# Routed window attention and MLP block, then two sign-weight convolutions with batch norm

A Trainium2 kernel in raw Bass, and a series of changes to it. Each change is traced through the code, then its result is given.

Each image is first taken through a positional convolution, a layer norm, window attention over the four best-matching windows, a local 5x5 convolution, an MLP and a first 3x3 convolution with sign weights. A second pass over pairs of images applies batch norm, ReLU and the second sign convolution, and a third pass adds the residual and stores the result. The tensor engine runs all matrix products into eight PSUM banks. The scalar engine runs the activations, the vector engine the arithmetic and statistics, gpsimd gathers the chosen values into `vsel`, and sync moves the data. The passes reuse slices of `arena`, and counted semaphores in `S` order the engines, with `key_off` handing the window offsets to registers.

## The inputs

The reference program's inputs, by name, type and shape:

~~~text
x: float32 [16, 128, 56, 56]
L0_conv_pos_w: float32 [128, 1, 3, 3]
L0_conv_pos_b: float32 [128]
L0_conv_ln1_g: float32 [128]
L0_conv_ln1_b: float32 [128]
L0_conv_qkv_w: float32 [128, 384]
L0_conv_qkv_b: float32 [384]
L0_conv_lepe_w: float32 [128, 1, 5, 5]
L0_conv_lepe_b: float32 [128]
L0_conv_wo_w: float32 [128, 128]
L0_conv_wo_b: float32 [128]
L0_conv_ln2_g: float32 [128]
L0_conv_ln2_b: float32 [128]
L0_conv_mlp_w1: float32 [128, 384]
L0_conv_mlp_b1: float32 [384]
L0_conv_mlp_w2: float32 [384, 128]
L0_conv_mlp_b2: float32 [128]
L1_conv_w1: float32 [128, 128, 3, 3]
L1_conv_gamma1: float32 [128]
L1_conv_beta1: float32 [128]
L1_conv_w2: float32 [128, 128, 3, 3]
L1_conv_gamma2: float32 [128]
L1_conv_beta2: float32 [128]
~~~

## The kernel

This version passes the check below.

~~~python
from contextlib import ExitStack
import numpy as np
import concourse.bass as bass
from concourse import mybir
F32 = mybir.dt.float32
F32R = mybir.dt.float32r
U32 = mybir.dt.uint32
ALU = mybir.AluOpType
ACT = mybir.ActivationFunctionType
AX = mybir.AxisListType
P = 128
H = W = 56
PIX = H * W
NWIN = 7
WIN = 8
WPIX = WIN * WIN
NW = NWIN * NWIN
STRIP = WIN * W
HEADS, HD = 4, 32
TOPK = 4
KEYS = TOPK * WPIX
PAIR = 2 * WPIX
HID = 3
SCALE = float(P) ** -0.5
LN_EPS = 1e-6
BN_EPS = 1e-5
LT = 112
NLT = PIX // LT
LPS = STRIP // LT
SHIFTS = [(0, 0), (0, 2), (0, 3), (1, 0)]
PLACES = [(0, 0), (0, 1), (1, 0), (1, 2), (2, 1), (3, 0), (3, 2), (4, 1)]
NS, NP = len(SHIFTS), len(PLACES)
VW = W + 4
VROWS = H + 6
RLEN = (WIN + 4) * VW
CW = W + 2
TAPS3 = [(dy, dx) for dy in (-1, 0, 1) for dx in (-1, 0, 1)]
VEC = {}
_n = 0
for _name, _k in [("pos_w", 9), ("pos_b", 1), ("ln1_g", 1), ("ln1_b", 1), ("qkv_b", 3), ("lepe_b", 1),
                  ("wo_b", 1), ("ln2_g", 1), ("ln2_b", 1), ("mlp_b1", HID), ("mlp_b2", 1), ("gamma1", 1),
                  ("beta1", 1), ("gamma2", 1), ("beta2", 1), ("lepe_taps", HEADS * NP)]:
    VEC[_name] = _n
    _n += _k
NVEC = _n
def lepe_cover():
    taken, out = set(), []
    for ty, tx in PLACES:
        row = []
        for sy, sx in SHIFTS:
            tap = (ty + sy, tx + sx)
            new = tap[0] < 5 and tap[1] < 5 and tap not in taken
            if new:
                taken.add(tap)
            row.append(tap if new else None)
        out.append(row)
    assert len(taken) == 25
    return out
def build(nc, x, vec, wqkv, wo, w1, w2, cw1, cw2, eye, centre, eye4, out, nb, dump=None):
    x3_dram = nc.dram_tensor("x3_scratch", [nb, P, PIX], F32).ap()
    y1_dram = nc.dram_tensor("y1_scratch", [nb, P, PIX], F32).ap()
    y2_dram = nc.dram_tensor("y2_scratch", [nb, P, PIX], F32).ap()
    with ExitStack() as ctx:
        def sb(name, shape, dt=F32):
            return ctx.enter_context(nc.sbuf_tensor(name, shape, dt))
        def sem(name):
            return ctx.enter_context(nc.semaphore(name))
        ps = ctx.enter_context(nc.psum_tensor("ps", [P, 8, 512], F32))
        vec_sb = sb("vec_sb", [P, NVEC])
        eye_sb = sb("eye_sb", [P, P])
        centre_sb = sb("centre_sb", [P, P])
        eye4_sb = sb("eye4_sb", [P, HD])
        mean_col = sb("mean_col", [P, 1])
        eps_col = sb("eps_col", [P, 2])
        wqkv_sb = sb("wqkv_sb", [P, 3 * P])
        wo_sb = sb("wo_sb", [P, P])
        w1_sb = sb("w1_sb", [P, HID * P])
        w2_sb = sb("w2_sb", [P, HID, P])
        cw_sign = sb("cw_sign", [P, 9, P], F32R)
        lepe_sb = sb("lepe_sb", [P, HEADS * NP, HD])
        bias = sb("bias", [P, 10])
        bq, bk, bv = (bias[:, i:i + 1] for i in range(3))
        bh = [bias[:, 3 + c:4 + c] for c in range(HID)]
        b_lepe = bias[:, 6:7]
        pos_centre = bias[:, 7:8]
        def v_(name, i=0):
            return vec_sb[:, VEC[name] + i:VEC[name] + i + 1]
        arena = sb("arena", [P, 6 * PIX])
        xin = arena[:, 0:PIX]
        x1 = arena[:, PIX:2 * PIX]
        x2 = arena[:, 2 * PIX:3 * PIX]
        xc = arena[:, 3 * PIX:4 * PIX]
        xhat = arena[:, 4 * PIX:5 * PIX]
        k_sb = arena[:, 5 * PIX:6 * PIX]
        q_sb = sb("q_sb", [P, 2, NWIN, HEADS, WPIX])
        vpad = sb("vpad", [P, VROWS * VW])
        shifted = sb("shifted", [P, 2, HEADS, RLEN])
        hid = shifted[:, :, 0:2, :].rearrange("p a g n -> p a (g n)")[:, :, 0:HID * STRIP].rearrange(
            "p a (c n) -> p a c n", c=HID)
        sq = hid[:, :, 0, :]
        vt = sb("vt", [P, NW * P])
        vsel = sb("vsel", [P, 2, 2, P])
        probs = sb("probs", [P, 2, 2, KEYS])
        probs_t = sb("probs_t", [P, 4 * P])
        neg_max = sb("neg_max", [P, 2, 2])
        row_sum = sb("row_sum", [P, 2, 2])
        row_inv = sb("row_inv", [P, 2, 2])
        lp = probs[:, :, :, :].rearrange("p a b k -> p a (b k)")[:, :, 0:STRIP]
        ln_small = sb("ln_small", [LT, 2, NLT])
        rstd_t = sb("rstd_t", [NLT, LT])
        win_sum = sb("win_sum", [P, NW])
        qk_win = sb("qk_win", [P, 2, NW])
        logits = sb("logits", [NW, NW])
        top8 = sb("top8", [NW, 8])
        top_i = sb("top_i", [NW, 8], U32)
        top_off = sb("top_off", [NW, TOPK], U32)
        key_off = sb("key_off", [1, NW * TOPK], U32)
        hi = sb("hi", [P, CW * CW], F32R)
        lo = sb("lo", [P, CW * CW], F32R)
        stats = sb("stats", [P, nb * NWIN, 6])
        bn_sb = sb("bn_sb", [P, 6])
        def img(t, s):
            return t[:, s * STRIP:(s + 1) * STRIP].rearrange("p (r x c) -> p r x c", r=WIN, c=WIN)
        def win(t, s):
            return t[:, s * STRIP:(s + 1) * STRIP].rearrange("p (x r c) -> p r x c", r=WIN, c=WIN)
        def inner(t, s):
            return t[:, :].rearrange("p (h w) -> p h w", w=CW)[:, 1 + WIN * s:1 + WIN * (s + 1), 1:1 + W]
        def rows(t, s):
            return t[:, s * STRIP:(s + 1) * STRIP].rearrange("p (r w) -> p r w", w=W)
        S = {n: sem(n) for n in (
            "setup_loaded", "setup_dve", "setup_pe", "x_loaded", "pos_done",
            "centred", "centred_copied", "squares", "variances", "eps_added", "roots", "rstd", "rstd_turned",
            "rstd_rows", "rstd_spread", "normed",
            "k_made", "v_made", "vt_made", "k_kept", "v_kept", "vt_kept",
            "win_sums", "win_qk_made", "win_qk_kept", "logits_made", "logits_kept", "top_values", "top_found",
            "offsets", "offsets_placed",
            "q_made", "q_kept", "scores_made", "max_found", "exp_done", "inv_done", "probs_scaled",
            "probs_turned", "turned_kept", "v_chosen", "mixed", "mixed_kept",
            "shifted0", "shifted1", "lepe_made", "lepe_kept", "projected", "x2_done",
            "hidden_made", "hidden_kept", "mlp_made", "x3_done", "hi_done", "lo_done",
            "conv_made", "conv_kept", "conv_stats", "x3_stored", "y1_stored",
            "b_loaded0", "b_loaded1", "relu_done", "b_hi", "b_lo", "b_made", "b_kept", "b_stats", "b_stored0",
            "b_stored1", "bn_dve", "bn_act", "c_loaded0", "c_loaded1", "c_sum", "c_relu", "c_stored0",
            "c_stored1", "pad_zero", "signs2_loaded", "held")}
        ns = len(SHIFTS) * HEADS * 16
        SLOT_STRIPS = (4, 3)
        block = ctx.enter_context(nc.Block())
        def hold(e, which, value):
            e.wait_ge(which, value)
            e.sem_inc(S["held"], 1)
        def image_loop(e, body):
            if nb > 1:
                with e.Fori(0, nb - 1) as b:
                    body(b, False)
            body(nb - 1, True)
        def window_rows(e, step):
            with e.Fori(0, NWIN // 2) as t:
                for half in range(2):
                    for j in range(NWIN):
                        step(2 * t + half, half, j, False)
            for j in range(NWIN):
                step(NWIN - 1, 0, j, True)
        @block.sync
        def _(e):
            loads = [(vec_sb, vec), (eye_sb, eye), (centre_sb, centre), (eye4_sb, eye4), (wqkv_sb, wqkv),
                     (wo_sb, wo), (w1_sb, w1)]
            for dst, src in loads:
                e.dma_start(dst[:, :], src).then_inc(S["setup_loaded"], 16)
            e.dma_start(w2_sb[:, :, :], w2.rearrange("(c p) n -> p c n", p=P)).then_inc(S["setup_loaded"], 16)
            e.dma_start(xhat[:, 0:9 * P], cw1).then_inc(S["setup_loaded"], 16)
            e.dma_start(xin, x[0]).then_inc(S["x_loaded"], 16)
            def image(b, last):
                if not last:
                    e.wait_ge(S["pos_done"], b * 9 + 9)
                    e.dma_start(xin, x[bass.ds(b + 1, 1)].rearrange("a p n -> (a p) n")).then_inc(S["x_loaded"], 16)
                e.wait_ge(S["offsets"], b + 1)
                e.dma_start(key_off[0:1, :], top_off[:, :]).then_inc(S["offsets_placed"], 16)
                e.wait_ge(S["v_kept"], b * NWIN + NWIN)
                for s in range(NWIN):
                    if s >= 2:
                        e.wait_ge(S["lepe_made"], b * NWIN + s - 1)
                    for k, (sy, sx) in enumerate(SHIFTS):
                        for g in range(HEADS):
                            at = WIN * s * VW + sy * VW + sx
                            e.dma_start(shifted[HD * k:HD * k + HD, s % 2, g, :],
                                        vpad[HD * g:HD * g + HD, at:at + RLEN]).then_inc(S[f"shifted{s % 2}"], 16)
                e.wait_ge(S["x3_done"], b * NWIN + NWIN)
                e.dma_start(x3_dram[bass.ds(b, 1)].rearrange("a p n -> (a p) n"), x2).then_inc(S["x3_stored"], 16)
                e.wait_ge(S["conv_kept"], b * NWIN + NWIN)
                e.dma_start(y1_dram[bass.ds(b, 1)].rearrange("a p n -> (a p) n"), xc).then_inc(S["y1_stored"], 16)
            image_loop(e, image)
            def part_b(b, i):
                yin, yout = arena[:, i * PIX:(i + 1) * PIX], arena[:, (2 + i) * PIX:(3 + i) * PIX]
                return yin, yout
            e.wait_ge(S["hidden_made"], 3 * NWIN * nb)
            e.dma_start(xhat[:, 0:9 * P], cw2).then_inc(S["signs2_loaded"], 16)
            e.wait_ge(S["y1_stored"], 16 * nb)
            e.wait_ge(S["x3_stored"], 16 * nb)
            for i in range(2):
                e.dma_start(arena[:, i * PIX:(i + 1) * PIX], y1_dram[i]).then_inc(S[f"b_loaded{i}"], 16)
            half = nb // 2
            def store_b(t, i):
                e.wait_ge(S["b_kept"], t * 2 * NWIN + (i + 1) * NWIN)
                e.dma_start(y2_dram[bass.ds(t * 2 + i, 1)].rearrange("a p n -> (a p) n"),
                            arena[:, (2 + i) * PIX:(3 + i) * PIX]).then_inc(S[f"b_stored{i}"], 16)
            def load_b(t, i):
                e.wait_ge(S["b_lo"], t * 2 * NWIN + (i + 1) * NWIN)
                e.dma_start(arena[:, i * PIX:(i + 1) * PIX],
                            y1_dram[bass.ds(t * 2 + i + 2, 1)].rearrange("a p n -> (a p) n")
                            ).then_inc(S[f"b_loaded{i}"], 16)
            if half > 1:
                with e.Fori(0, half - 1) as t:
                    for i in range(2):
                        load_b(t, i)
                        store_b(t, i)
            for i in range(2):
                store_b(half - 1, i)
            for i in range(2):
                e.wait_ge(S[f"b_stored{i}"], 16 * half)
            e.wait_ge(S["b_stats"], NWIN * nb)
            def load_c(t, i):
                e.dma_start(arena[:, 2 * i * PIX:(2 * i + 1) * PIX],
                            y2_dram[bass.ds(t * 2 + i, 1)].rearrange("a p n -> (a p) n")).then_inc(S[f"c_loaded{i}"], 16)
                e.dma_start(arena[:, (2 * i + 1) * PIX:(2 * i + 2) * PIX],
                            x3_dram[bass.ds(t * 2 + i, 1)].rearrange("a p n -> (a p) n")).then_inc(S[f"c_loaded{i}"], 16)
            def store_c(t, i):
                e.wait_ge(S["c_relu"], t * 2 + i + 1)
                e.dma_start(out[bass.ds(t * 2 + i, 1)].rearrange("a p n -> (a p) n"),
                            arena[:, 2 * i * PIX:(2 * i + 1) * PIX]).then_inc(S[f"c_stored{i}"], 16)
            for i in range(2):
                load_c(0, i)
            if half > 1:
                with e.Fori(0, half - 1) as t:
                    for i in range(2):
                        store_c(t, i)
                        e.wait_ge(S[f"c_stored{i}"], 16 * t + 16)
                        load_c(t + 1, i)
            for i in range(2):
                store_c(half - 1, i)
            for i in range(2):
                e.wait_ge(S[f"c_stored{i}"], 16 * half)
        @block.tensor
        def _(e):
            e.wait_ge(S["setup_loaded"], 144)
            for c in range(3):
                e.matmul(ps[:, 0, c:c + 1], wqkv_sb[:, c * P:(c + 1) * P], v_("ln1_b"), start=True, stop=True)
            for c in range(HID):
                mm = e.matmul(ps[:, 0, 3 + c:4 + c], w1_sb[:, c * P:(c + 1) * P], v_("ln2_b"), start=True, stop=True)
            mm.then_inc(S["setup_pe"], 1)
            def layer_norm(b, n, src):
                lb, off = 2 * NWIN, n * NWIN
                for s in range(NWIN):
                    if s >= 3:
                        e.wait_ge(S["squares"], b * lb + off + s - 2)
                    mm = e.matmul(ps[:, 5 + s % 3, 0:STRIP], centre_sb[:, :], src[:, s * STRIP:(s + 1) * STRIP],
                                  start=True, stop=True)
                    mm.then_inc(S["centred"], 1)
                    if s:
                        var_cols(b, n, s - 1)
                var_cols(b, n, NWIN - 1)
                e.wait_ge(S["rstd"], b * 2 + n + 1)
                e.transpose(ps[0:NLT, 1, 0:LT], ln_small[:, 0, :], eye_sb[0:LT, 0:LT]).then_inc(S["rstd_turned"], 1)
                e.wait_ge(S["rstd_rows"], b * 2 + n + 1)
                for s in range(NWIN):
                    if s >= 2:
                        e.wait_ge(S["normed"], b * lb + off + s - 1)
                    for i in range(LPS):
                        k = LPS * s + i
                        mm = e.matmul(ps[:, 3 + s % 2, i * LT:(i + 1) * LT],
                                      eye_sb[0:NLT, k:k + 1].to_broadcast([NLT, P]), rstd_t[:, :],
                                      start=True, stop=True)
                    mm.then_inc(S["rstd_spread"], 1)
            def var_cols(b, n, s):
                e.wait_ge(S["squares"], b * 2 * NWIN + n * NWIN + s + 1)
                for i in range(LPS):
                    k = LPS * s + i
                    mm = e.matmul(ps[0:LT, 2, k:k + 1], sq[:, s % 2, i * LT:(i + 1) * LT], mean_col[:, :],
                                  start=True, stop=True)
                mm.then_inc(S["variances"], 1)
            def q_project(b, r):
                e.matmul(ps[:, 5, 0:STRIP], wqkv_sb[:, 0:P],
                         xhat[:, bass.ds(r * STRIP, STRIP)], start=True, stop=True).then_inc(S["q_made"], 1)
            regs = [e.alloc_register(f"pe_key{i}") for i in range(TOPK)]
            def scores(b, w, half, j, queries=None):
                e.load(regs, key_off[0:1, bass.ds(w * TOPK, TOPK)])
                at = [e.snap(r, min_val=0, max_val=(NW - 1) * WPIX) for r in regs]
                if queries is not None:
                    e.wait_ge(S["q_kept"], queries)
                for p in range(2):
                    for i in range(TOPK):
                        mm = e.matmul(ps[:, (half * NWIN + j) % 2, p * KEYS + i * WPIX:p * KEYS + (i + 1) * WPIX],
                                      q_sb[:, half, j, 2 * p:2 * p + 2, :].rearrange("p h q -> p (h q)"),
                                      k_sb[:, bass.ds(at[i], WPIX)], start=True, stop=True)
                mm.then_inc(S["scores_made"], 1)
            def image(b, last):
                e.wait_ge(S["pos_done"], b * 9 + 9)
                layer_norm(b, 0, x1)
                e.wait_ge(S["normed"], b * 2 * NWIN + NWIN)
                for s in range(NWIN):
                    xs = xhat[:, s * STRIP:(s + 1) * STRIP]
                    e.wait_ge(S["k_kept"], b * NWIN + s)
                    e.matmul(ps[:, 6, 0:STRIP], wqkv_sb[:, P:2 * P], xs, start=True, stop=True).then_inc(S["k_made"], 1)
                    e.wait_ge(S["v_kept"], b * NWIN + s)
                    e.matmul(ps[:, 7, 0:STRIP], wqkv_sb[:, 2 * P:3 * P], xs, start=True, stop=True).then_inc(S["v_made"], 1)
                    e.wait_ge(S["vt_kept"], b * 2 * NWIN + 2 * s)
                    for j in range(NWIN):
                        w = xhat[:, s * STRIP + j * WPIX:s * STRIP + (j + 1) * WPIX]
                        for o in (0, WPIX):
                            mm = e.matmul(ps[o:o + WPIX, j // 4, (j % 4) * P:(j % 4 + 1) * P], w,
                                          wqkv_sb[:, 2 * P:3 * P], start=True, stop=True)
                    mm.then_inc(S["vt_made"], 1)
                e.wait_ge(S["win_sums"], b + 1)
                e.matmul(ps[:, 2, 0:NW], wqkv_sb[:, 0:P], win_sum[:, :], start=True, stop=True)
                e.matmul(ps[:, 2, NW:2 * NW], wqkv_sb[:, P:2 * P], win_sum[:, :], start=True,
                         stop=True).then_inc(S["win_qk_made"], 1)
                e.wait_ge(S["win_qk_kept"], b * 2 + 2)
                e.matmul(ps[0:NW, 2, 128:128 + NW], qk_win[:, 0, :], qk_win[:, 1, :], start=True,
                         stop=True).then_inc(S["logits_made"], 1)
                q_project(b, 0)
                e.wait_ge(S["k_kept"], b * NWIN + NWIN)
                e.wait_ge(S["vt_kept"], b * 2 * NWIN + 2 * NWIN)
                e.wait_ge(S["logits_kept"], b + 1)
                hold(e, S["offsets_placed"], b * 16 + 16)
                scores(b, 0, 0, 0, b * 4 * NWIN + 4)
                scores(b, 1, 0, 1)
                def step(r, half, j, tail):
                    n = b * NW + r * NWIN + j
                    slot = (half * NWIN + j) % 2
                    e.wait_ge(S["probs_scaled"], n * 2 + 2)
                    for p in range(2):
                        for f in range(2):
                            mm = e.transpose(ps[:, 2, (2 * p + f) * P:(2 * p + f + 1) * P],
                                             probs[:, slot, p, f * P:(f + 1) * P], eye_sb[:, :])
                    mm.then_inc(S["probs_turned"], 1)
                    if j == 2 and not tail:
                        e.wait_ge(S["q_kept"], b * 4 * NWIN + r * 4 + 4)
                        q_project(b, r + 1)
                    if j < NWIN - 2:
                        scores(b, r * NWIN + j + 2, half, j + 2)
                    elif not tail:
                        scores(b, r * NWIN + j + 2, 1 - half, j + 2 - NWIN,
                               b * 4 * NWIN + r * 4 + 8 if j == NWIN - 2 else None)
                    e.wait_ge(S["turned_kept"], n + 1)
                    e.wait_ge(S["v_chosen"], n * 4 + 4)
                    if j == 0:
                        e.wait_ge(S["mixed_kept"], b * NWIN + r + 1)
                    for f in range(2):
                        for h in range(HEADS):
                            mm = e.matmul(ps[HD * h:HD * h + HD, 3 + half, j * WPIX:(j + 1) * WPIX],
                                          vsel[:, slot, f, HD * h:HD * h + HD],
                                          probs_t[:, (2 * (h // 2) + f) * P + (h % 2) * WPIX:
                                                  (2 * (h // 2) + f) * P + (h % 2 + 1) * WPIX],
                                          start=(f == 0), stop=(f == 1))
                    mm.then_inc(S["mixed"], 1)
                window_rows(e, step)
                def lepe(s):
                    if s == 0:
                        e.wait_ge(S["v_kept"], b * NWIN + NWIN)
                    e.wait_ge(S[f"shifted{s % 2}"], (b * SLOT_STRIPS[s % 2] + s // 2 + 1) * ns)
                    if s >= 2:
                        e.wait_ge(S["lepe_kept"], b * NWIN + s - 1)
                    for t, (ty, tx) in enumerate(PLACES):
                        for g in range(HEADS):
                            src = shifted[:, s % 2, g, :].rearrange("p (h w) -> p h w", w=VW)
                            mm = e.matmul(ps[HD * g:HD * g + HD, 6 + s % 2, 0:STRIP],
                                          lepe_sb[:, g * NP + t, :], src[:, ty:ty + WIN, tx:tx + W],
                                          start=(t == 0), stop=(t == NP - 1))
                    mm.then_inc(S["lepe_made"], 1)
                lepe(0)
                e.wait_ge(S["mixed_kept"], b * NWIN + NWIN + 2)
                for s in range(NWIN):
                    if s + 1 < NWIN:
                        lepe(s + 1)
                    if s >= 2:
                        e.wait_ge(S["x2_done"], b * NWIN + s - 1)
                    e.wait_ge(S["lepe_kept"], b * NWIN + s + 1)
                    e.matmul(ps[:, s % 2, 0:STRIP], wo_sb[:, :], win(xc, s), start=True, stop=False)
                    e.matmul(ps[:, s % 2, 0:STRIP], wo_sb[:, :], lp[:, s % 2, :], start=False,
                             stop=True).then_inc(S["projected"], 1)
                e.wait_ge(S["x2_done"], b * NWIN + NWIN)
                layer_norm(b, 1, x2)
                def hidden(s):
                    if s == 0:
                        e.wait_ge(S["normed"], b * 2 * NWIN + 2 * NWIN)
                    else:
                        e.wait_ge(S["hidden_kept"], b * 3 * NWIN + 3 * s)
                    for c in range(HID):
                        e.matmul(ps[:, 5 + c, 0:STRIP], w1_sb[:, c * P:(c + 1) * P],
                                 xhat[:, s * STRIP:(s + 1) * STRIP], start=True, stop=True).then_inc(S["hidden_made"], 1)
                hidden(0)
                for s in range(NWIN):
                    if s + 1 < NWIN:
                        hidden(s + 1)
                    e.wait_ge(S["hidden_kept"], b * 3 * NWIN + 3 * s + 3)
                    if s >= 2:
                        e.wait_ge(S["x3_done"], b * NWIN + s - 1)
                    for c in range(HID):
                        mm = e.matmul(ps[:, s % 2, 0:STRIP], w2_sb[:, c, :], hid[:, s % 2, c, :],
                                      start=(c == 0), stop=(c == HID - 1))
                    mm.then_inc(S["mlp_made"], 1)
                binary_conv(b, cw_sign, S["hi_done"], S["lo_done"], S["conv_kept"], S["conv_made"])
            def binary_conv(b, signs, hi_done, lo_done, kept, made):
                for s in range(NWIN):
                    have = min(s + 2, NWIN)
                    e.wait_ge(hi_done, b * NWIN + have)
                    e.wait_ge(lo_done, b * NWIN + have)
                    if s >= 2:
                        e.wait_ge(kept, b * NWIN + s - 1)
                    else:
                        e.wait_ge(kept, b * NWIN)
                    for t, (dy, dx) in enumerate(TAPS3):
                        for part in (hi, lo):
                            src = part[:, :].rearrange("p (h w) -> p h w", w=CW)
                            mm = e.matmul(ps[:, 3 + s % 2, 0:STRIP], signs[:, t, :],
                                          src[:, WIN * s + 1 + dy:WIN * s + 1 + dy + WIN, 1 + dx:1 + dx + W],
                                          start=(t == 0 and part is hi), stop=(t == 8 and part is lo))
                    mm.then_inc(made, 1)
            image_loop(e, image)
            e.sem_inc(S["b_made"], NWIN)
            e.wait_ge(S["setup_dve"], 12)
            with e.Fori(0, nb) as b:
                binary_conv(b, cw_sign, S["b_hi"], S["b_lo"], S["b_kept"], S["b_made"])
        @block.scalar
        def _(e):
            def layer_norm(b, n):
                lb, off = 2 * NWIN, n * NWIN
                if n == 0:
                    e.wait_ge(S["y1_stored"], b * 16)
                    e.wait_ge(S["conv_stats"], b * NWIN)
                for s in range(NWIN):
                    e.wait_ge(S["centred"], b * lb + off + s + 1)
                    e.activation(xc[:, s * STRIP:(s + 1) * STRIP], ps[:, 5 + s % 3, 0:STRIP], ACT.Copy
                                 ).then_inc(S["centred_copied"], 1)
                    if s >= 2:
                        e.wait_ge(S["variances"], b * lb + off + s - 1)
                    e.activation(sq[:, s % 2, :], ps[:, 5 + s % 3, 0:STRIP], ACT.Square).then_inc(S["squares"], 1)
                e.wait_ge(S["eps_added"], b * 2 + n + 1)
                e.activation(ln_small[:, 1, :], ln_small[:, 0, :], ACT.Sqrt).then_inc(S["roots"], 1)
            def q_keep(b, half):
                for h in range(HEADS):
                    e.activation(q_sb[HD * h:HD * h + HD, half, :, h, :],
                                 ps[HD * h:HD * h + HD, 5, 0:STRIP].rearrange("p (j q) -> p j q", q=WPIX),
                                 ACT.Identity, bias=bq[HD * h:HD * h + HD, :], scale=SCALE).then_inc(S["q_kept"], 1)
            def exp(n, slot):
                e.wait_ge(S["max_found"], n + 1)
                for p in range(2):
                    e.activation(probs[:, slot, p, :], ps[:, slot, p * KEYS:(p + 1) * KEYS], ACT.Exp,
                                 bias=neg_max[:, slot, p:p + 1],
                                 accum_out=row_sum[:, slot, p:p + 1]).then_inc(S["exp_done"], 1)
            def image(b, last):
                layer_norm(b, 0)
                for s in range(NWIN):
                    e.wait_ge(S["k_made"], b * NWIN + s + 1)
                    e.activation(k_sb[:, s * STRIP:(s + 1) * STRIP], ps[:, 6, 0:STRIP], ACT.Identity,
                                 bias=bk).then_inc(S["k_kept"], 1)
                    e.wait_ge(S["v_made"], b * NWIN + s + 1)
                    dst = vpad[:, :].rearrange("p (h w) -> p h w", w=VW)[:, 2 + WIN * s:2 + WIN * (s + 1), 2:2 + W]
                    e.activation(dst.rearrange("p r (x c) -> p r x c", c=WIN),
                                 ps[:, 7, 0:STRIP].rearrange("p (x r c) -> p r x c", r=WIN, c=WIN), ACT.Identity,
                                 bias=bv).then_inc(S["v_kept"], 1)
                e.wait_ge(S["q_made"], b * NWIN + 1)
                q_keep(b, 0)
                exp(b * NW, 0)
                exp(b * NW + 1, 1)
                def step(r, half, j, tail):
                    n = b * NW + r * NWIN + j
                    slot = (half * NWIN + j) % 2
                    e.wait_ge(S["probs_turned"], n + 1)
                    e.activation(probs_t[:, :], ps[:, 2, :], ACT.Copy).then_inc(S["turned_kept"], 1)
                    if j == 2 and not tail:
                        e.wait_ge(S["q_made"], b * NWIN + r + 2)
                        q_keep(b, 1 - half)
                    if j < NWIN - 2 or not tail:
                        exp(n + 2, slot)
                window_rows(e, step)
                for s in range(NWIN):
                    e.wait_ge(S["lepe_made"], b * NWIN + s + 1)
                    if s >= 2:
                        e.wait_ge(S["projected"], b * NWIN + s - 1)
                    e.activation(lp[:, s % 2, :], ps[:, 6 + s % 2, 0:STRIP], ACT.Identity,
                                 bias=b_lepe).then_inc(S["lepe_kept"], 1)
                layer_norm(b, 1)
                for s in range(NWIN + 1):
                    if s < NWIN:
                        if s >= 2:
                            e.wait_ge(S["mlp_made"], b * NWIN + s - 1)
                        for c in range(HID):
                            e.wait_ge(S["hidden_made"], b * 3 * NWIN + 3 * s + c + 1)
                            e.activation(hid[:, s % 2, c, :], ps[:, 5 + c, 0:STRIP], ACT.Gelu,
                                         bias=bh[c]).then_inc(S["hidden_kept"], 1)
                    if s >= 1:
                        e.wait_ge(S["x3_done"], b * NWIN + s)
                        e.activation(inner(hi, s - 1), rows(x2, s - 1), ACT.Copy).then_inc(S["hi_done"], 1)
                for s in range(NWIN):
                    e.wait_ge(S["conv_made"], b * NWIN + s + 1)
                    e.activation(xc[:, s * STRIP:(s + 1) * STRIP], ps[:, 3 + s % 2, 0:STRIP],
                                 ACT.Copy).then_inc(S["conv_kept"], 1)
            image_loop(e, image)
            def bn_root(k):
                e.wait_ge(S["bn_dve"], k * 10 + 2)
                e.activation(bn_sb[:, 2:3], bn_sb[:, 1:2], ACT.Sqrt).then_inc(S["bn_act"], 1)
            bn_root(0)
            e.wait_ge(S["bn_dve"], 6)
            def part_b(t, i):
                b = t * 2 + i
                yin, yout = arena[:, i * PIX:(i + 1) * PIX], arena[:, (2 + i) * PIX:(3 + i) * PIX]
                e.wait_ge(S[f"b_loaded{i}"], 16 * t + 16)
                e.wait_ge(S[f"b_stored{i}"], 16 * t)
                e.wait_ge(S["b_stats"], t * 2 * NWIN)
                for s in range(NWIN + 2):
                    if s < NWIN:
                        e.wait_ge(S["b_made"], b * NWIN + min(s + 2, NWIN))
                        ys = yin[:, s * STRIP:(s + 1) * STRIP]
                        e.activation(ys, ys, ACT.Relu, bias=bn_sb[:, 5:6], scale=bn_sb[:, 4:5]).then_inc(S["relu_done"], 1)
                        e.wait_ge(S["relu_done"], b * NWIN + s + 1)
                        e.activation(inner(hi, s), rows(yin, s), ACT.Copy).then_inc(S["b_hi"], 1)
                    if s >= 2:
                        e.wait_ge(S["b_made"], b * NWIN + NWIN + s - 1)
                        e.activation(yout[:, (s - 2) * STRIP:(s - 1) * STRIP], ps[:, 3 + s % 2, 0:STRIP],
                                     ACT.Copy).then_inc(S["b_kept"], 1)
            with e.Fori(0, nb // 2) as t:
                part_b(t, 0)
                part_b(t, 1)
            bn_root(1)
            e.wait_ge(S["bn_dve"], 16)
            with e.Fori(0, nb // 2) as t:
                for i in range(2):
                    e.wait_ge(S["c_sum"], t * 2 + i + 1)
                    u = arena[:, 2 * i * PIX:(2 * i + 1) * PIX]
                    e.activation(u, u, ACT.Relu, bias=bn_sb[:, 5:6]).then_inc(S["c_relu"], 1)
        @block.gpsimd
        def _(e):
            e.memset(q_sb[:, :, :, :, :], 0.0).then_inc(S["pad_zero"], 1)
            e.memset(vpad[:, :], 0.0).then_inc(S["pad_zero"], 1)
            e.memset(hi[:, :].bitcast(F32), 0.0).then_inc(S["pad_zero"], 1)
            e.memset(lo[:, :].bitcast(F32), 0.0).then_inc(S["pad_zero"], 1)
            e.memset(mean_col[:, :], 1.0 / P).then_inc(S["pad_zero"], 1)
            regs = [e.alloc_register(f"pool_key{i}") for i in range(TOPK)]
            def choose(b, r, slot, j):
                w = r * NWIN + j
                n = b * NW + w
                e.load(regs, key_off[0:1, bass.ds(w * TOPK, TOPK)])
                at = [e.snap(q, min_val=0, max_val=(NW - 1) * WPIX) for q in regs]
                hold(e, S["mixed"], n + 1)
                for i in range(TOPK):
                    o = WPIX * (i % 2)
                    e.tensor_copy(vsel[o:o + WPIX, slot, i // 2, :],
                                  vt[o:o + WPIX, bass.ds(at[i] * 2, P)]).then_inc(S["v_chosen"], 1)
            def image(b, last):
                e.wait_ge(S["offsets_placed"], b * 16 + 16)
                hold(e, S["vt_kept"], b * 2 * NWIN + 2 * NWIN)
                window_rows(e, lambda r, half, j, tail: choose(b, r, (half * NWIN + j) % 2, j))
            e.sem_inc(S["mixed"], 2)
            image_loop(e, image)
        @block.vector
        def _(e):
            e.wait_ge(S["setup_loaded"], 144)
            e.wait_ge(S["setup_pe"], 1)
            e.wait_ge(S["pad_zero"], 5)
            n_setup = [0]
            def mark(ins):
                n_setup[0] += 1
                ins.then_inc(S["setup_dve"], 1)
            mark(e.tensor_tensor(bias[:, 0:3], ps[:, 0, 0:3], vec_sb[:, VEC["qkv_b"]:VEC["qkv_b"] + 3], ALU.add))
            mark(e.tensor_tensor(bias[:, 3:6], ps[:, 0, 3:6], vec_sb[:, VEC["mlp_b1"]:VEC["mlp_b1"] + 3], ALU.add))
            mark(e.tensor_scalar(wqkv_sb[:, :], wqkv_sb[:, :], v_("ln1_g"), None, ALU.mult))
            mark(e.tensor_scalar(w1_sb[:, :], w1_sb[:, :], v_("ln2_g"), None, ALU.mult))
            mark(e.tensor_scalar(pos_centre, v_("pos_w", 4), 1.0, None, ALU.add))
            mark(e.tensor_tensor(lepe_sb[:, :, :], eye4_sb[:, :].unsqueeze(1).to_broadcast([P, HEADS * NP, HD]),
                                 vec_sb[:, VEC["lepe_taps"]:VEC["lepe_taps"] + HEADS * NP].unsqueeze(2)
                                 .to_broadcast([P, HEADS * NP, HD]), ALU.mult))
            def signs():
                negative, raw = k_sb[:, 0:9 * P], xhat[:, 0:9 * P]
                mark(e.tensor_scalar(negative, raw, 0.0, None, ALU.is_lt))
                e.wait_ge(S["setup_dve"], n_setup[0])
                mark(e.scalar_tensor_tensor(out=cw_sign[:, :, :].rearrange("p t c -> p (t c)"), in0=raw,
                                            scalar=0.0, in1=negative, op0=ALU.is_gt, op1=ALU.subtract))
            signs()
            e.wait_ge(S["setup_dve"], n_setup[0])
            mark(e.tensor_tensor(b_lepe, v_("lepe_b"), bv, ALU.add))
            mark(e.tensor_scalar(bq, bq, SCALE, None, ALU.mult))
            e.wait_ge(S["setup_dve"], n_setup[0])
            e.sem_inc(S["mixed_kept"], 2)
            order = [4, 0, 1, 2, 3, 5, 6, 7, 8]
            def pos_tap(base, k):
                t = order[k]
                dy, dx = TAPS3[t]
                if k == 0:
                    e.tensor_scalar(x1, xin, pos_centre, v_("pos_b"), ALU.mult, ALU.add).then_inc(S["pos_done"], 1)
                    return
                a, i = (z.rearrange("p (h w) -> p h w", w=W) for z in (x1, xin))
                y0, y1 = max(0, -dy), H - max(0, dy)
                c0, c1 = max(0, -dx), W - max(0, dx)
                e.wait_ge(S["pos_done"], base + k)
                acc = a[:, y0:y1, c0:c1]
                e.scalar_tensor_tensor(out=acc, in0=i[:, y0 + dy:y1 + dy, c0 + dx:c1 + dx], scalar=v_("pos_w", t),
                                       in1=acc, op0=ALU.mult, op1=ALU.add).then_inc(S["pos_done"], 1)
            def layer_norm(b, n, put):
                lb, off = 2 * NWIN, n * NWIN
                e.wait_ge(S["variances"], b * lb + off + NWIN)
                e.tensor_scalar(ln_small[:, 0, :], ps[0:LT, 2, 0:NLT], LN_EPS, None, ALU.add).then_inc(S["eps_added"], 1)
                e.wait_ge(S["roots"], b * 2 + n + 1)
                e.reciprocal(ln_small[:, 0, :], ln_small[:, 1, :]).then_inc(S["rstd"], 1)
                e.wait_ge(S["rstd_turned"], b * 2 + n + 1)
                e.tensor_copy(rstd_t[:, :], ps[0:NLT, 1, 0:LT]).then_inc(S["rstd_rows"], 1)
                e.wait_ge(S["centred_copied"], b * lb + off + NWIN)
                for s in range(NWIN):
                    e.wait_ge(S["rstd_spread"], b * lb + off + s + 1)
                    e.tensor_tensor(put(xhat, s), img(xc, s),
                                    ps[:, 3 + s % 2, 0:STRIP].rearrange("p (r x c) -> p r x c", r=WIN, c=WIN),
                                    ALU.mult).then_inc(S["normed"], 1)
            def row_max(n, slot):
                e.wait_ge(S["scores_made"], n + 1)
                e.tensor_reduce(neg_max[:, slot, :], ps[:, slot, :].rearrange("p (a k) -> p a k", a=2), AX.X,
                                ALU.max, negate=True).then_inc(S["max_found"], 1)
            def scale_probs(n, slot):
                e.wait_ge(S["exp_done"], n * 2 + 2)
                e.reciprocal(row_inv[:, slot, :], row_sum[:, slot, :]).then_inc(S["inv_done"], 1)
                e.wait_ge(S["inv_done"], n + 1)
                for p in range(2):
                    e.tensor_scalar(probs[:, slot, p, :], probs[:, slot, p, :], row_inv[:, slot, p:p + 1], None,
                                    ALU.mult).then_inc(S["probs_scaled"], 1)
            for k in range(9):
                if k == 0:
                    e.wait_ge(S["x_loaded"], 16)
                pos_tap(0, k)
            def image(b, last):
                layer_norm(b, 0, win)
                for s in range(NWIN):
                    e.wait_ge(S["vt_made"], b * NWIN + s + 1)
                    e.tensor_copy(vt[:, s * NWIN * P:(s * NWIN + 4) * P], ps[:, 0, :]).then_inc(S["vt_kept"], 1)
                    e.tensor_copy(vt[:, (s * NWIN + 4) * P:(s + 1) * NWIN * P], ps[:, 1, 0:3 * P]
                                  ).then_inc(S["vt_kept"], 1)
                    if s == 0:
                        e.wait_ge(S["normed"], b * 2 * NWIN + NWIN)
                        e.tensor_reduce(win_sum[:, :], xhat.rearrange("p (w q) -> p w q", q=WPIX), AX.X,
                                        ALU.add).then_inc(S["win_sums"], 1)
                e.wait_ge(S["win_qk_made"], b + 1)
                e.tensor_scalar(qk_win[:, 0, :], ps[:, 2, 0:NW], SCALE / WPIX, bq, ALU.mult,
                                ALU.add).then_inc(S["win_qk_kept"], 1)
                e.tensor_scalar(qk_win[:, 1, :], ps[:, 2, NW:2 * NW], 1.0 / WPIX, bk, ALU.mult,
                                ALU.add).then_inc(S["win_qk_kept"], 1)
                e.wait_ge(S["logits_made"], b + 1)
                e.tensor_copy(logits[:, :], ps[0:NW, 2, 128:128 + NW]).then_inc(S["logits_kept"], 1)
                hold(e, S["logits_kept"], b + 1)
                e.max(top8[:, :], logits[:, :]).then_inc(S["top_values"], 1)
                hold(e, S["top_values"], b + 1)
                e.max_index(top_i[:, :], top8[:, :], logits[:, :]).then_inc(S["top_found"], 1)
                e.wait_ge(S["top_found"], b + 1)
                e.tensor_scalar(top_off[:, :], top_i[:, 0:TOPK], float(WPIX), None, ALU.mult).then_inc(S["offsets"], 1)
                row_max(b * NW, 0)
                row_max(b * NW + 1, 1)
                scale_probs(b * NW, 0)
                def step(r, half, j, tail):
                    n = b * NW + r * NWIN + j
                    slot = (half * NWIN + j) % 2
                    if j < NWIN - 2 or not tail:
                        row_max(n + 2, slot)
                    if j < NWIN - 1 or not tail:
                        scale_probs(n + 1, 1 - slot)
                    if j == NWIN - 1:
                        e.wait_ge(S["mixed"], n + 3)
                        e.tensor_copy(xc[:, bass.ds(r * STRIP, STRIP)], ps[:, 3 + half, 0:STRIP]
                                      ).then_inc(S["mixed_kept"], 1)
                window_rows(e, step)
                e.wait_ge(S["x3_stored"], b * 16)
                for s in range(NWIN):
                    e.wait_ge(S["projected"], b * NWIN + s + 1)
                    e.scalar_tensor_tensor(out=x2[:, s * STRIP:(s + 1) * STRIP], in0=ps[:, s % 2, 0:STRIP],
                                           scalar=v_("wo_b"), in1=x1[:, s * STRIP:(s + 1) * STRIP], op0=ALU.add,
                                           op1=ALU.add).then_inc(S["x2_done"], 1)
                layer_norm(b, 1, img)
                for s in range(NWIN):
                    e.wait_ge(S["mlp_made"], b * NWIN + s + 1)
                    xs = x2[:, s * STRIP:(s + 1) * STRIP]
                    e.scalar_tensor_tensor(out=xs, in0=ps[:, s % 2, 0:STRIP], scalar=v_("mlp_b2"), in1=xs,
                                           op0=ALU.add, op1=ALU.add).then_inc(S["x3_done"], 1)
                    if not last:
                        if s == 0:
                            e.wait_ge(S["x_loaded"], b * 16 + 32)
                        pos_tap(b * 9 + 9, s)
                    e.wait_ge(S["hi_done"], b * NWIN + s + 1)
                    e.tensor_tensor(inner(lo, s), rows(x2, s), inner(hi, s).bitcast(F32),
                                    ALU.subtract).then_inc(S["lo_done"], 1)
                for s in range(NWIN):
                    e.wait_ge(S["conv_kept"], b * NWIN + s + 1)
                    e.bn_stats(stats[:, bass.ds(b * NWIN + s, 1), :].rearrange("p a k -> p (a k)"),
                               xc[:, s * STRIP:(s + 1) * STRIP]).then_inc(S["conv_stats"], 1)
                    if not last and s in (0, 1):
                        pos_tap(b * 9 + 9, NWIN + s)
            image_loop(e, image)
            def batch_norm(k, counted, gamma, beta):
                def m(ins, n):
                    ins.then_inc(S["bn_dve"], n)
                e.wait_ge(counted, nb * NWIN)
                m(e.bn_aggr(bn_sb[:, 0:2], stats[:, :, :].rearrange("p a k -> p (a k)")), 1)
                e.wait_ge(S["bn_dve"], k * 10 + 1)
                m(e.tensor_scalar(bn_sb[:, 1:2], bn_sb[:, 1:2], BN_EPS, None, ALU.add), 1)
                e.wait_ge(S["bn_act"], k + 1)
                m(e.reciprocal(bn_sb[:, 3:4], bn_sb[:, 2:3]), 1)
                e.wait_ge(S["bn_dve"], k * 10 + 3)
                if k:
                    e.wait_ge(S["relu_done"], nb * NWIN)
                m(e.tensor_tensor(bn_sb[:, 4:5], bn_sb[:, 3:4], gamma, ALU.mult), 1)
                e.wait_ge(S["bn_dve"], k * 10 + 4)
                m(e.tensor_tensor(bn_sb[:, 2:3], bn_sb[:, 0:1], bn_sb[:, 4:5], ALU.mult), 1)
                e.wait_ge(S["bn_dve"], k * 10 + 5)
                m(e.tensor_tensor(bn_sb[:, 5:6], beta, bn_sb[:, 2:3], ALU.subtract), 5)
            batch_norm(0, S["conv_stats"], v_("gamma1"), v_("beta1"))
            e.wait_ge(S["signs2_loaded"], 16)
            signs()
            def part_b(t, i):
                b = t * 2 + i
                yin = arena[:, i * PIX:(i + 1) * PIX]
                for s in range(NWIN + 2):
                    if s < NWIN:
                        e.wait_ge(S["b_hi"], b * NWIN + s + 1)
                        e.tensor_tensor(inner(lo, s), rows(yin, s), inner(hi, s).bitcast(F32),
                                        ALU.subtract).then_inc(S["b_lo"], 1)
                    if s >= 2:
                        e.wait_ge(S["b_kept"], b * NWIN + s - 1)
                        e.bn_stats(stats[:, bass.ds(b * NWIN + s - 2, 1), :].rearrange("p a k -> p (a k)"),
                                   arena[:, (2 + i) * PIX + (s - 2) * STRIP:(2 + i) * PIX + (s - 1) * STRIP]).then_inc(S["b_stats"], 1)
            e.wait_ge(S["bn_dve"], 10)
            with e.Fori(0, nb // 2) as t:
                part_b(t, 0)
                part_b(t, 1)
            batch_norm(1, S["b_stats"], v_("gamma2"), v_("beta2"))
            e.wait_ge(S["bn_dve"], 20)
            with e.Fori(0, nb // 2) as t:
                for i in range(2):
                    e.wait_ge(S[f"c_loaded{i}"], 32 * t + 32)
                    u = arena[:, 2 * i * PIX:(2 * i + 1) * PIX]
                    e.scalar_tensor_tensor(out=u, in0=u, scalar=bn_sb[:, 4:5],
                                           in1=arena[:, (2 * i + 1) * PIX:(2 * i + 2) * PIX], op0=ALU.mult,
                                           op1=ALU.add).then_inc(S["c_sum"], 1)
def lay_out(inputs, nb):
    f = {k: np.asarray(v) for k, v in inputs.items()}
    vec = np.zeros((P, NVEC), np.float32)
    def put(name, a, k=1):
        vec[:, VEC[name]:VEC[name] + k] = a
    L0 = "L0_conv_"
    put("pos_w", f[L0 + "pos_w"].reshape(P, 9), 9)
    for name in ("pos_b", "ln1_g", "ln1_b", "lepe_b", "wo_b", "ln2_g", "ln2_b", "mlp_b2"):
        put(name, f[L0 + name].reshape(P, 1))
    put("qkv_b", f[L0 + "qkv_b"].reshape(3, P).T, 3)
    put("mlp_b1", f[L0 + "mlp_b1"].reshape(HID, P).T, HID)
    for name in ("gamma1", "beta1", "gamma2", "beta2"):
        put(name, f["L1_conv_" + name].reshape(P, 1))
    lepe = f[L0 + "lepe_w"].reshape(P, 5, 5)
    for t, row in enumerate(lepe_cover()):
        for k, tap in enumerate(row):
            for g in range(HEADS):
                if tap is not None:
                    vec[HD * k:HD * k + HD, VEC["lepe_taps"] + g * NP + t] = lepe[HD * g:HD * g + HD, tap[0], tap[1]]
    def conv(w):
        return np.ascontiguousarray(w.transpose(1, 2, 3, 0).reshape(P, 9 * P))
    eye = np.eye(P, dtype=np.float32)
    return {
        "x": np.ascontiguousarray(f["x"].reshape(-1, P, PIX)[:nb]),
        "vec": vec,
        "wqkv": f[L0 + "qkv_w"], "wo": f[L0 + "wo_w"], "w1": f[L0 + "mlp_w1"], "w2": f[L0 + "mlp_w2"],
        "cw1": conv(f["L1_conv_w1"]), "cw2": conv(f["L1_conv_w2"]),
        "eye": eye, "centre": eye - np.float32(1.0 / P), "eye4": np.tile(eye[0:HD, 0:HD], (4, 1)),
    }
def kernel(**inputs):
    import concourse.bacc as _bacc
    from concourse.bass_utils import run_bass_kernel_spmd as _run
    nb = inputs["x"].shape[0]
    arrays = lay_out(inputs, nb)
    nc = _bacc.Bacc("TRN2", target_bir_lowering=False, num_devices=1)
    aps = {n: nc.dram_tensor(n, a.shape, F32, kind="ExternalInput").ap() for n, a in arrays.items()}
    out = nc.dram_tensor("out", (nb, P, PIX), F32, kind="ExternalOutput").ap()
    build(nc, **aps, out=out, nb=nb)
    r = _run(nc, [arrays], core_ids=[0])
    return r.results[0]["out"].reshape(nb, P, H, W)
~~~

## The check

Each version is built for the chip and then run in the instruction-level simulator with its race detector on. The run must end, and the outputs must be finite and agree with the reference within bounds. A version can fail by a data race (a PSUM bank conflict among them), a semaphore race, a deadlock, NaN or inf, wrong values, a read of memory that it has not written, or a refusal by the build. The simulator fills memory that was never written with NaN and refuses most reads of bytes that still belong to an earlier tile.

## Change 1, to the kernel above

~~~diff
--- before.py
+++ after.py
@@ -141,13 +141,10 @@
             "conv_made", "conv_kept", "conv_stats", "x3_stored", "y1_stored",
             "b_loaded0", "b_loaded1", "relu_done", "b_hi", "b_lo", "b_made", "b_kept", "b_stats", "b_stored0",
             "b_stored1", "bn_dve", "bn_act", "c_loaded0", "c_loaded1", "c_sum", "c_relu", "c_stored0",
-            "c_stored1", "pad_zero", "signs2_loaded", "held")}
+            "c_stored1", "pad_zero", "signs2_loaded")}
         ns = len(SHIFTS) * HEADS * 16
         SLOT_STRIPS = (4, 3)
         block = ctx.enter_context(nc.Block())
-        def hold(e, which, value):
-            e.wait_ge(which, value)
-            e.sem_inc(S["held"], 1)
         def image_loop(e, body):
             if nb > 1:
                 with e.Fori(0, nb - 1) as b:
@@ -281,11 +278,11 @@
                 e.matmul(ps[:, 5, 0:STRIP], wqkv_sb[:, 0:P],
                          xhat[:, bass.ds(r * STRIP, STRIP)], start=True, stop=True).then_inc(S["q_made"], 1)
             regs = [e.alloc_register(f"pe_key{i}") for i in range(TOPK)]
-            def scores(b, w, half, j, queries=None):
+            def scores(b, w, half, j):
+                if j == 0:
+                    pass
                 e.load(regs, key_off[0:1, bass.ds(w * TOPK, TOPK)])
                 at = [e.snap(r, min_val=0, max_val=(NW - 1) * WPIX) for r in regs]
-                if queries is not None:
-                    e.wait_ge(S["q_kept"], queries)
                 for p in range(2):
                     for i in range(TOPK):
                         mm = e.matmul(ps[:, (half * NWIN + j) % 2, p * KEYS + i * WPIX:p * KEYS + (i + 1) * WPIX],
@@ -320,8 +317,9 @@
                 e.wait_ge(S["k_kept"], b * NWIN + NWIN)
                 e.wait_ge(S["vt_kept"], b * 2 * NWIN + 2 * NWIN)
                 e.wait_ge(S["logits_kept"], b + 1)
-                hold(e, S["offsets_placed"], b * 16 + 16)
-                scores(b, 0, 0, 0, b * 4 * NWIN + 4)
+                e.wait_ge(S["offsets_placed"], b * 16 + 16)
+                e.wait_ge(S["q_kept"], b * 4 * NWIN + 4)
+                scores(b, 0, 0, 0)
                 scores(b, 1, 0, 1)
                 def step(r, half, j, tail):
                     n = b * NW + r * NWIN + j
@@ -338,8 +336,9 @@
                     if j < NWIN - 2:
                         scores(b, r * NWIN + j + 2, half, j + 2)
                     elif not tail:
-                        scores(b, r * NWIN + j + 2, 1 - half, j + 2 - NWIN,
-                               b * 4 * NWIN + r * 4 + 8 if j == NWIN - 2 else None)
+                        if j == NWIN - 2:
+                            e.wait_ge(S["q_kept"], b * 4 * NWIN + r * 4 + 8)
+                        scores(b, r * NWIN + j + 2, 1 - half, j + 2 - NWIN)
                     e.wait_ge(S["turned_kept"], n + 1)
                     e.wait_ge(S["v_chosen"], n * 4 + 4)
                     if j == 0:
@@ -506,7 +505,6 @@
                 yin, yout = arena[:, i * PIX:(i + 1) * PIX], arena[:, (2 + i) * PIX:(3 + i) * PIX]
                 e.wait_ge(S[f"b_loaded{i}"], 16 * t + 16)
                 e.wait_ge(S[f"b_stored{i}"], 16 * t)
-                e.wait_ge(S["b_stats"], t * 2 * NWIN)
                 for s in range(NWIN + 2):
                     if s < NWIN:
                         e.wait_ge(S["b_made"], b * NWIN + min(s + 2, NWIN))
@@ -541,14 +539,14 @@
                 n = b * NW + w
                 e.load(regs, key_off[0:1, bass.ds(w * TOPK, TOPK)])
                 at = [e.snap(q, min_val=0, max_val=(NW - 1) * WPIX) for q in regs]
-                hold(e, S["mixed"], n + 1)
+                e.wait_ge(S["mixed"], n + 1)
                 for i in range(TOPK):
                     o = WPIX * (i % 2)
                     e.tensor_copy(vsel[o:o + WPIX, slot, i // 2, :],
                                   vt[o:o + WPIX, bass.ds(at[i] * 2, P)]).then_inc(S["v_chosen"], 1)
             def image(b, last):
                 e.wait_ge(S["offsets_placed"], b * 16 + 16)
-                hold(e, S["vt_kept"], b * 2 * NWIN + 2 * NWIN)
+                e.wait_ge(S["vt_kept"], b * 2 * NWIN + 2 * NWIN)
                 window_rows(e, lambda r, half, j, tail: choose(b, r, (half * NWIN + j) % 2, j))
             e.sem_inc(S["mixed"], 2)
             image_loop(e, image)
@@ -642,9 +640,9 @@
                                 ALU.add).then_inc(S["win_qk_kept"], 1)
                 e.wait_ge(S["logits_made"], b + 1)
                 e.tensor_copy(logits[:, :], ps[0:NW, 2, 128:128 + NW]).then_inc(S["logits_kept"], 1)
-                hold(e, S["logits_kept"], b + 1)
+                e.wait_ge(S["logits_kept"], b + 1)
                 e.max(top8[:, :], logits[:, :]).then_inc(S["top_values"], 1)
-                hold(e, S["top_values"], b + 1)
+                e.wait_ge(S["top_values"], b + 1)
                 e.max_index(top_i[:, :], top8[:, :], logits[:, :]).then_inc(S["top_found"], 1)
                 e.wait_ge(S["top_found"], b + 1)
                 e.tensor_scalar(top_off[:, :], top_i[:, 0:TOPK], float(WPIX), None, ALU.mult).then_inc(S["offsets"], 1)
~~~

The change drops `hold` and its `held` semaphore in favour of plain `wait_ge` calls, moves the `q_kept` waits out of `scores` to its callers, and removes the scalar `part_b` wait on `b_stats`. Two things are to be checked: whether each `e.load` of `key_off` runs only after `offsets_placed` reaches its value, and whether `bn_stats` has finished reading a `yout` strip before the scalar engine rewrites it.

`held` is incremented in `hold` and no line waits on it, so a plain `wait_ge` keeps every order that `hold` gave. On the tensor engine `e.wait_ge(S["offsets_placed"], b * 16 + 16)` stands ahead of `scores(b, 0, 0, 0)`, and all loads of the image follow in that stream. On gpsimd the same wait precedes `window_rows`. One DMA per image adds 16, and the next one waits for `offsets` to reach b + 2, which the vector engine raises after image b's windows are mixed, so the count means that image b's offsets have landed. The moved `q_kept` waits keep their values.

In scalar `part_b` the slot's earlier image is b - 2. The first `yout` write, at s = 2, waits for `b_made` to reach 7b + 8. Seven are preset, so strip 0 of image b is convolved. That convolution waited for `b_lo` to reach 7b + 2, a vector subtract behind all seven `bn_stats` of image b - 2. The Trainium skill's PSUM page calls the VectorE queue a strict FIFO, so those reads are over.

Verdict: it passes the check.

Result: the version passed the check.

## Change 2, on top of change 1

~~~diff
--- before.py
+++ after.py
@@ -214,7 +214,7 @@
                 store_b(half - 1, i)
             for i in range(2):
                 e.wait_ge(S[f"b_stored{i}"], 16 * half)
-            e.wait_ge(S["b_stats"], NWIN * nb)
+            e.wait_ge(S["b_made"], NWIN * nb)
             def load_c(t, i):
                 e.dma_start(arena[:, 2 * i * PIX:(2 * i + 1) * PIX],
                             y2_dram[bass.ds(t * 2 + i, 1)].rearrange("a p n -> (a p) n")).then_inc(S[f"c_loaded{i}"], 16)
@@ -505,6 +505,7 @@
                 yin, yout = arena[:, i * PIX:(i + 1) * PIX], arena[:, (2 + i) * PIX:(3 + i) * PIX]
                 e.wait_ge(S[f"b_loaded{i}"], 16 * t + 16)
                 e.wait_ge(S[f"b_stored{i}"], 16 * t)
+                e.wait_ge(S["b_stats"], t * 2 * NWIN)
                 for s in range(NWIN + 2):
                     if s < NWIN:
                         e.wait_ge(S["b_made"], b * NWIN + min(s + 2, NWIN))
~~~

The change makes the sync engine wait on `b_made` instead of `b_stats` before `load_c`, and puts a wait on `b_stats` into the scalar `part_b`. Two things are to be checked: whether the scalar wait on `b_stats` keeps `yout` intact until the earlier pair's `bn_stats` reads are done, and whether every `bn_stats` read of `arena` is finished before `load_c` overwrites those bytes.

Vector's `bn_stats` adds 1 to `b_stats` per strip, 14 per pair of images. The scalar line waits for `t * 2 * NWIN`, or 14t, so all such reads of earlier pairs are counted before pair t rewrites `yout`. Those reads, and the subtracts ahead of them in the vector stream, wait for `b_kept` and `b_hi` increments that the scalar engine issued before, so no circle forms.

Ahead of `load_c`, both `b_stored` semaphores reach `16 * half`. `store_b` waited for `b_kept`, so all convolutions are finished. `b_made` began at 7 and is past `NWIN * nb` by then, so the new wait adds nothing. The last convolutions needed `b_lo` for all seven strips of image nb - 1. In vector's `part_b` the subtract of strip 6 sits at s = 6, behind the `bn_stats` of strips 0 to 3 and ahead of those of strips 4, 5 and 6.

No sync wait covers these three. They read `arena[:, 3 * PIX:4 * PIX]`, where the second DMA of `load_c(0, 1)` writes x3. That write is unordered against the read of strip 4, which is a data race on `arena`.

Verdict: it fails with a data race.

Result: the version failed with a data race.

~~~text
RaceCondition: Single-core race (core 0)
WRITE(arena) without proper synchronization with prior op READ(arena) which is DVE instruction #4736, but this WRITE is only synchronized with DVE instructions through #4735. The current op is SDMA packets on HWDGE queue of SP (qSPDynamicHW) engines 0,1,2,3,4,5,6,7,8,9,10,11,12,13,14,15 (#1901 on engine 0).
Prior Instruction I-9827 : DVE BNStats out=[dt.float32@stats_set:R[DVE_tmp_9832][[672, 128], [1, 6]]] in=[dt.float32@arena_set+11200:[[18816, 128], [1, 448]]]  update:S[b_stats]++1
Current Instruction I-408 :  SP DMACopy out=[dt.float32@arena_set+9408:[[18816, 128], [1, 3136]]] in=[dt.float32@x3_scratch_set+401408:[[3136, 128], [1, 3136]]] queue=qSPDynamicHW mode=Copy oob_is_err=True cce_op=AluOpType.bypass single_packet=False ant_dge_precooked=True  update:S[c_loaded1]+=16
~~~

## Change 3, to the kernel above

~~~diff
--- before.py
+++ after.py
@@ -320,8 +320,9 @@
                 e.wait_ge(S["k_kept"], b * NWIN + NWIN)
                 e.wait_ge(S["vt_kept"], b * 2 * NWIN + 2 * NWIN)
                 e.wait_ge(S["logits_kept"], b + 1)
-                hold(e, S["offsets_placed"], b * 16 + 16)
-                scores(b, 0, 0, 0, b * 4 * NWIN + 4)
+                e.wait_ge(S["offsets_placed"], b * 16 + 16)
+                e.wait_ge(S["q_kept"], b * 4 * NWIN + 4)
+                scores(b, 0, 0, 0)
                 scores(b, 1, 0, 1)
                 def step(r, half, j, tail):
                     n = b * NW + r * NWIN + j
~~~

The change replaces the tensor engine's `hold` on `offsets_placed` with a plain `wait_ge`, and moves the `q_kept` wait for an image's first window ahead of the call to `scores`. Two things are to be checked: whether the first half of `q_sb` is complete before the first score matmuls read it, and whether the first `e.load` of `key_off` runs only after `offsets_placed` reaches `b * 16 + 16`.

`q_keep` runs four activations, one per head, and each adds 1 to `q_kept`. An image makes seven such calls, one before the windows and one at j == 2 of rows 0 to 5, so it adds 28. The value `b * 4 * NWIN + 4` is therefore reached with the fourth activation of `q_keep(b, 0)`, which fills half 0. The wait stands before `scores(b, 0, 0, 0)`, so both it and `scores(b, 1, 0, 1)` read a finished half. The scalar engine needs `q_made` at 7b + 1 for this, and `q_project(b, 0)` is issued earlier in the tensor stream, so waiting before the load closes no circle.

One DMA per image writes `key_off` and adds 16 to `offsets_placed`. The next image's DMA needs `offsets` at b + 2, which the vector engine raises after image b's windows are mixed, so no two are in flight together and `b * 16 + 16` means the data has landed. The plain wait precedes the `e.load` inside `scores` in the same stream. The dropped `sem_inc` raised `held`, on which no line waits.

Verdict: it passes the check.

Result: the version passed the check.
